# A change to a kernel

A Trainium2 kernel in raw Bass. Each change is traced through the code before it is run; then its result is given, and at the end why.

## The inputs

From the reference program:

~~~python
kernel_name = 'mk_gnn_resnorm_d4_gnn_r8_2a2450'
~~~

The reference program's inputs, by name, type and shape:

~~~text
x: float32 [3750, 128]
src: int32 [123750]
dst: int32 [123750]
edge_attr_10: float32 [123750, 10]
edge_attr_4: float32 [123750, 4]
edge_type_32: int32 [123750]
edge_weight: float32 [123750]
edge_weight1: float32 [123750, 1]
node_vec1: float32 [3750, 1]
L0_gnn_basis1: float32 [8, 128, 128]
L0_gnn_coeff1: float32 [32, 8]
L0_gnn_bias1: float32 [128]
L0_gnn_basis2: float32 [8, 128, 128]
L0_gnn_coeff2: float32 [32, 8]
L0_gnn_bias2: float32 [128]
L1_gnn_weight: float32 [128, 128]
L1_gnn_bias: float32 [128]
L2_gnn_W1: float32 [128, 128]
L2_gnn_as1: float32 [8, 16]
L2_gnn_ad1: float32 [8, 16]
L2_gnn_b1: float32 [128]
L2_gnn_W2: float32 [128, 128]
L2_gnn_as2: float32 [8, 16]
L2_gnn_ad2: float32 [8, 16]
L2_gnn_b2: float32 [128]
L3_gnn_W_sc0: float32 [32, 32]
L3_gnn_W_sc1: float32 [32, 32]
L3_gnn_W_l10: float32 [32, 32]
L3_gnn_W_l11: float32 [32, 32]
L3_gnn_W_l20: float32 [64, 32]
L3_gnn_W_l21: float32 [64, 32]
L3_gnn_W_fc1: float32 [10, 100]
L3_gnn_W_fc2: float32 [100, 128]
~~~

## The kernel

This version passes the check below. Parts that the changes do not touch are left out, as marked.

~~~python
# ... lines 1 to 4 stand in the diff
F32 = mybir.dt.float32
BF16 = mybir.dt.bfloat16
I32 = mybir.dt.int32
ALU = mybir.AluOpType
ACT = mybir.ActivationFunctionType
AX_X = mybir.AxisListType.X
DVE_ENGINE = mybir.EngineType.DVE
P = 128
N, E, D = 3750, 123750, 128
REL, BASES = 32, 8
HEADS, CH = 8, 16
MUL, HID, LEN = 32, 100, 10
BLKS = -(-N // P)
NPAD = BLKS * P
LAST = N - (BLKS - 1) * P
ACC = NPAD + P
SLOT_BUFS = 16
PHASES = 3
GRPS = -(-(N + E) // (P * SLOT_BUFS * PHASES)) * PHASES
TILES = SLOT_BUFS * GRPS
SLOTS = TILES * P
EP, EC = 125, 990
assert EP * EC == E
SB = 15
SBATCHES = EC // SB
# ... lines 30 to 36 stand in the diff
    def __init__(self, sem):
        self.sem, self.base = sem, 0
    def at(self, n):
        return self.base + n
    def passed(self, n):
# ... lines 42 to 52 stand in the diff
def stage_memory(nc, ctx, tag):
    def sb(name, shape, dt):
        return ctx.enter_context(nc.sbuf_tensor(f"{tag}_{name}", shape, dt))
    def ps(name, shape, dt):
        return ctx.enter_context(nc.psum_tensor(f"{tag}_{name}", shape, dt))
    return sb, ps
def over_columns(ap, count):
# ... lines 60 to 64 left out
    env.ident = env.keep("ident", [P, P], F32)
    env.ident_bf = env.keep("ident_bf", [P, P], BF16)
    env.iota_bf = env.keep("iota_bf", [P, P], BF16)
    env.iota_row = env.keep("iota_row", [P, P], F32)
    env.above = env.keep("above", [P, P], F32)
    env.below = env.keep("below", [P, P], F32)
    env.ones = env.keep("ones", [P, P], F32)
    env.tile_mask = env.keep("tile_mask", [P, SLOT_BUFS], F32)
    env.head_mask = env.keep("head_mask", [P, HEADS], F32)
    env.head_sel = env.keep("head_sel", [P, HEADS], F32)
    env.head_sel_t = env.keep("head_sel_t", [HEADS, P], F32)
    env.head_rows = env.keep("head_rows", [P, P], F32)
    env.tile_sel = env.keep("tile_sel", [P, SLOT_BUFS], F32)
    env.other_tile = env.keep("other_tile", [P, SLOT_BUFS], F32)
    env.first_idx = env.keep("first_idx", [P, FIRSTS], I32)
    env.x = env.keep("x", [P, BLKS + 1, D], F32)
    env.stats = env.keep("stats", [P, BLKS, 6], F32)
    env.mean = env.keep("mean", [P, BLKS], F32)
    env.spread = env.keep("spread", [P, BLKS], F32)
    env.rstd = env.keep("rstd", [P, BLKS], F32)
    env.eps = env.keep("eps", [P, 1], F32)
    env.src_idx = env.keep("src_idx", [P, TILES + PHASES * SLOT_BUFS], I32)
    env.dst_rel = env.keep("dst_rel", [P, TILES + SLOT_BUFS], F32)
    env.win = env.keep("win", [1, 2 + TILES], I32)
    env.idx_stage = env.keep("idx_stage", [P, SLOT_BUFS], I32)
    env.tab_idx = env.keep("tab_idx", [P, TILES + SLOT_BUFS], I32, env.till_last)
    env.w = env.keep("w", [P, TILES + SLOT_BUFS], F32, env.till_last)
    env.w1 = env.keep("w1", [P, TILES + SLOT_BUFS], F32, env.till_last)
    env.start = env.keep("start", [P, TILES + SLOT_BUFS], F32, env.till_last)
# ... lines 94 to 96 left out
        sb, ps = stage_memory(nc, ctx, "setup")
        pt = ps("pt", [P, 512], F32)
        block = ctx.enter_context(nc.Block())
# ... lines 100 to 145 left out
        def _(pe):
            pe.wait_ge(consts.sem, 3)
            pe.transpose(pt[0:HEADS, 0:P], env.head_sel[:, :], env.ident[:, :]).then_inc(sel_t.sem, 1)
        @block.sync
        def _(sp):
            sp.dma_start(env.x[:, 0:BLKS - 1, :],
                         inp["x"][0:(BLKS - 1) * P, :].rearrange("(b p) f -> p b f", p=P)).then_inc(x_in.sem, 16)
            sp.wait_ge(zeroed.sem, 1)
            sp.dma_start(env.x[0:LAST, BLKS - 1, :], inp["x"][(BLKS - 1) * P:N, :]).then_inc(x_in.sem, 16)
            sp.wait_ge(x_in.sem, 32)
# ... lines 156 to 165 left out
def sort_edges(env, inp, records, relation_layers, weights_dram, table):
    assert P == 128
    nc = env.nc
    with ExitStack() as ctx:
        sb, ps = stage_memory(nc, ctx, "sort")
# ... lines 171 to 201 left out
                sp.dma_start(tile[:, :], inp[name].rearrange("(p c) -> p c", c=EC)).then_inc(s["loaded"], 16)
            sp.dma_start(w1_in[:, :], inp["edge_weight1"].rearrange("(p c) o -> p (c o)", c=EC)).then_inc(s["loaded"], 16)
        relation_weights(env, relation_layers, weights_dram, load_edges)
        with ExitStack() as inner:
            cnt = inner.enter_context(nc.psum_tensor("sort_cnt", [P, 512], F32))
# ... lines 207 to 291 left out
            def _(act):
                table_on_act(act)
# ... lines 294 to 319 left out
        before = sb("before", [EP, SB], F32)
        slot_i = sb("slot_i", [EP, 3, SB], I32)
        rows = sb("rows", [EP, 2, SB], I32)
# ... lines 323 to 331 left out
        block = ctx.enter_context(nc.Block())
# ... lines 333 to 335 left out
        def _(sp):
            sp.dma_start(ea_in[:, :, :], inp["edge_attr_4"].rearrange("(p c) k -> p c k", c=EC)).then_inc(s["attr_in"], 16)
            sp.dma_start(len_in[:, :, :], inp["edge_attr_10"].rearrange("(p c) k -> p c k", c=EC)).then_inc(s["attr_in"], 16)
# ... lines 339 to 444 left out
        sb, ps = stage_memory(nc, ctx, "reload")
# ... lines 446 to 450 left out
        block = ctx.enter_context(nc.Block())
        @block.sync
        def _(sp):
            sp.dma_start(rec[:, :, :], records.rearrange("(p q) k -> p q k", p=P)).then_inc(got, 16)
        @block.vector
        def _(dve):
            dve.memset(dst[:, TILES:], 0.0)
            dve.wait_ge(got, 16)
            dve.tensor_copy(dst[:, 0:TILES], rec[:, :, R_DST]).then_inc(dst_ready, 1)
            dve.tensor_copy(env.win[:, 2:], rec[0:1, :, R_DST])
            dve.tensor_copy(env.src_idx[:, 0:TILES], rec[:, :, R_SRC])
            dve.tensor_copy(env.tab_idx[:, 0:TILES], rec[:, :, R_TAB])
            dve.wait_ge(wide, 1)
            dve.tensor_tensor(env.dst_rel[:, 0:TILES], dst[:, 0:TILES], base[:, 0:TILES], ALU.subtract)
            dve.tensor_copy(env.first_idx[:, :], firsts[:, 0:FIRSTS])
        @block.scalar
        def _(act):
            act.wait_ge(got, 16)
            act.copy(env.w[:, 0:TILES], rec[:, :, R_W])
            act.copy(env.w1[:, 0:TILES], rec[:, :, R_W1])
            act.copy(env.start[:, 0:TILES], rec[:, :, R_START])
        @block.tensor
        def _(pe):
            pe.wait_ge(dst_ready, 1)
            assert FIRSTS * P == 1024
            for half in range(2):
                cols = slice(half * 512, half * 512 + 512)
                pe.matmul(base[:, cols], env.ones[0:1, :], dst[0:1, cols], start=True, stop=True)
            for j in range(FIRSTS):
                mm = pe.matmul(firsts[:, j:j + 1], dst[0:1, j * P:(j + 1) * P], env.ones[0:1, 0:1], start=True, stop=True)
            mm.then_inc(wide, 1)
def relation_weights(env, layers, weights_dram, early_loads):
    nc = env.nc
    cols = 512
    halves = 2
    chunks = D * D // cols // halves
    groups = chunks // 4
    parts = halves * len(layers)
    with ExitStack() as ctx:
        sb, ps = stage_memory(nc, ctx, "relw")
# ... lines 491 to 494 left out
        s = {n: env.sig(f"relw_{n}").sem for n in ("loaded", "zeroed", "mixed", "copied")}
        stored = [env.sig(f"relw_stored{h}").sem for h in range(2)]
        assert parts * REL == P
        block = ctx.enter_context(nc.Block())
# ... lines 499 to 506 left out
        def _(dve):
            dve.memset(coeff_t[:, :], 0.0).then_inc(s["zeroed"], 1)
            copy_out(dve, dve.tensor_copy, 1)
        @block.scalar
        def _(act):
            copy_out(act, act.copy, 0)
        @block.tensor
        def _(pe):
            pe.wait_ge(s["loaded"], 32 * parts)
            for c in range(chunks):
                if c >= 4 and c % 4 == 0:
                    pe.wait_ge(s["copied"], c)
                pe.matmul(mix_ps[c % 4][:, :], coeff_t[:, :], basis_sb[:, c * cols:(c + 1) * cols], start=True,
                          stop=True).then_inc(s["mixed"], 1)
# ... lines 521 to 541 left out
    cols = 512
# ... lines 543 to 551 left out
    rows = table.rearrange("(n r) f -> n (r f)", r=REL)
# ... lines 553 to 577 left out
        pe.sem_inc(s["turned"], 1)
# ... lines 579 to 589 left out
def second_table(env, weights_dram, table, hidden, bias):
    nc = env.nc
    cols = 512
    chunks = REL * D // cols
    with ExitStack() as ctx:
        sb, ps = stage_memory(nc, ctx, "table2")
# ... lines 596 to 602 left out
        rows = table.rearrange("(n r) f -> n (r f)", r=REL)
        block = ctx.enter_context(nc.Block())
# ... lines 605 to 621 left out
        def _(dve):
            dve.sem_inc(s["out_dve"], 2)
            with dve.Fori(0, BLKS // 2) as i:
                for h in range(2):
                    blk = i * 2 + h
                    dve.wait_ge(stored[h], i * 16 + 16)
                    for c in range(1, chunks, 2):
                        dve.wait_ge(s["made"], blk * chunks + (2 * chunks + c + 1))
                        dve.tensor_copy(row[:, h, c * cols:(c + 1) * cols], out_ps[c % 4][:, :]).then_inc(s["out_dve"], 1)
        @block.tensor
        def _(pe):
            pe.sem_inc(s["made"], 2 * chunks)
# ... lines 634 to 644 left out
        def _(sp):
            sp.dma_start(bias_sb[:, :], bias.rearrange("(f o) -> f o", o=1)).then_inc(s["bias_in"], 16)
            sp.dma_start(weights[:, :, :], weights_dram.rearrange("r (d f) -> d r f", d=D)).then_inc(s["weights_in"], 16)
            for h in range(2):
                sp.sem_inc(stored[h], 16)
            with sp.Fori(0, BLKS // 2) as i:
                for h in range(2):
                    blk = i * 2 + h
                    sp.wait_ge(s["out_act"], blk * (chunks // 2) + (chunks // 2 + 2))
                    sp.wait_ge(s["out_dve"], blk * (chunks // 2) + (chunks // 2 + 2))
# ... lines 655 to 673 stand in the diff
        skip_runtime_bounds_check_because="sorted destinations are node numbers")[1]
def one_hots_on_act(act, env, tile, count, dist, hot, made, made_at, ready, ready_at):
    if ready_at is not None:
        act.wait_ge(ready, ready_at)
    for k in range(count):
        last = act.activation(dist[:, k, :], env.iota_row[:, :], ACT.Abs, scale=-1.0, bias=env.dst_rel[:, bass.ds(tile + k, 1)])
    last.then_inc(made, 1)
    act.wait_ge(made, made_at)
    act.activation(hot, dist[:, 0:count, :], ACT.Relu, scale=-1.0, bias=1.0).then_inc(ready, count)
# ... lines 683 to 756 stand in the diff
        sb, ps = stage_memory(nc, ctx, tag)
        mem = memory(sb, ps)
# ... lines 759 to 762 left out
        names = ("x_staged", "turned", "prepared", "applied", "used")
        sig = {n: env.sig(f"node_{n}") for n in names}
        s = {n: v.sem for n, v in sig.items()}
        v = {n: v.at for n, v in sig.items()}
        block = ctx.enter_context(nc.Block())
        @block.scalar
        def _(act):
            def stage_x(blk, h):
                act.copy(x_now[:, h, :], env.x[:, bass.ds(blk, 1), :]).then_inc(s["x_staged"], 1)
# ... lines 772 to 801 left out
        def _(dve):
            dve.sem_inc(s["used"], 2)
            with dve.Fori(0, BLKS // 2) as i:
                for h in range(2):
                    blk = i * 2 + h
                    dve.wait_ge(s["applied"], blk + v["applied"](3))
                    use(dve, mem, blk, h, out_ps[h]).then_inc(s["used"], 1)
        turns = BLKS + 1 if from_x else 0
        for n, count in (("x_staged", turns), ("turned", turns), ("prepared", BLKS), ("applied", BLKS + 2),
                         ("used", BLKS + 2)):
            sig[n].passed(count)
def add_and_measure(env, dve, mem, blk, h, update, scale=None, bias_row=None):
# ... lines 814 to 823 left out
def normalize(env, tag, store=None):
# ... lines 825 to 828 left out
        def _(act):
            act.wait_ge(measured.sem, measured.at(1))
            act.activation(env.rstd[:, :], env.rstd[:, :], ACT.Sqrt, bias=env.eps[:, 0:1]).then_inc(rooted.sem, 1)
# ... lines 832 to 854 left out
            def _(sp):
                sp.wait_ge(normed.sem, normed.at(BLKS))
                count = store(sp, stored.sem)
                sp.wait_ge(stored.sem, stored.at(16 * count))
                stored.passed(16 * count)
# ... lines 860 to 875 left out
        acc = ctx.enter_context(env.nc.sbuf_tensor("rel_acc", [P, 1, ACC], F32))
# ... lines 877 to 882 left out
    sig = env.sig("small_loaded")
    with env.nc.Block() as block:
        @block.sync
        def _(sp):
            for to, frm in pairs:
                sp.dma_start(to, frm, allow_slow_non_contiguous=True).then_inc(sig.sem, 16)
            sp.wait_ge(sig.sem, sig.at(16 * len(pairs)))
# ... lines 890 to 903 left out
def gcn_layer(env, inp, x_in, side):
    nc = env.nc
    with ExitStack() as ctx:
        acc = ctx.enter_context(nc.sbuf_tensor("gcn_acc", [P, 2, ACC], F32))
        weight = ctx.enter_context(nc.sbuf_tensor("gcn_weight", [P, D], F32))
# ... lines 909 to 913 left out
        with ExitStack() as inner:
            deg_ps = inner.enter_context(nc.psum_tensor("gcn_deg", [P, 512], F32))
# ... lines 916 to 918 left out
            def _(pe):
                for b in range(BLKS):
                    mm = pe.matmul(deg_ps[:, b:b + 1], acc[0:1, 1, b * P:(b + 1) * P], env.ones[0:1, 0:1], start=True,
                                   stop=True)
                mm.then_inc(turned, 1)
            @block.vector
            def _(dve):
                dve.wait_ge(turned, 1)
                dve.tensor_scalar(dinv[:, :], deg_ps[:, 0:BLKS], 1.0, None, ALU.max).then_inc(floored, 1)
                dve.wait_ge(rooted, 1)
                dve.reciprocal(dinv[:, :], dinv[:, :])
            @block.scalar
            def _(act):
                act.wait_ge(floored, 1)
                act.activation(dinv[:, :], dinv[:, :], ACT.Sqrt).then_inc(rooted, 1)
# ... lines 934 to 944 left out
def project_nodes(env, tag, from_x, prepare, weights, width, table, scale=None):
    nc = env.nc
    with ExitStack() as ctx:
        rows = ctx.enter_context(nc.sbuf_tensor(f"{tag}_rows", [P, BLKS, width], F32))
# ... lines 949 to 961 left out
        sig = env.sig("table_stored")
        with nc.Block() as block:
            @block.sync
            def _(sp):
                sp.dma_start(table.rearrange("(b p) f -> p b f", p=P), rows[:, :, :]).then_inc(sig.sem, 16)
                sp.wait_ge(sig.sem, sig.at(16))
# ... lines 968 to 971 left out
        sb, ps = stage_memory(nc, ctx, tag)
# ... lines 973 to 977 left out
        turn_ps, score_ps = ps("turn", [P, 512], F32), ps("score", [P, 512], F32)
        sig = {n: env.sig(f"att_{n}") for n in ("turned", "copied", "scored")}
        block = ctx.enter_context(nc.Block())
        @block.tensor
        def _(pe):
            pe.transpose(turn_ps[:, 0:P], combined[:, 0:D], env.ident[:, :]).then_inc(sig["turned"].sem, 1)
            pe.wait_ge(sig["copied"].sem, sig["copied"].at(1))
            pe.matmul(score_ps[:, 0:2 * HEADS], w_t[:, :], per_head[:, :], start=True, stop=True).then_inc(sig["scored"].sem, 1)
        @block.vector
        def _(dve):
            for k in range(2):
                dve.tensor_scalar(per_head[:, k * HEADS:(k + 1) * HEADS], env.head_mask[:, :], att[:, k:k + 1], None, ALU.mult)
            dve.wait_ge(sig["turned"].sem, sig["turned"].at(1))
            dve.tensor_copy(w_t[:, :], turn_ps[:, 0:P]).then_inc(sig["copied"].sem, 1)
            dve.wait_ge(sig["scored"].sem, sig["scored"].at(1))
            dve.tensor_copy(combined[:, D:D + 2 * HEADS], score_ps[:, 0:2 * HEADS])
# ... lines 994 to 1029 left out
        sb, ps = stage_memory(nc, ctx, "crossing")
# ... lines 1031 to 1034 left out
        block = ctx.enter_context(nc.Block())
        @block.tensor
        def _(pe):
            pe.wait_ge(s["by_tile"], 1)
            for half in range(2):
                mm = pe.matmul(fold_ps[0:HEADS, half * 512:half * 512 + 512], env.head_sel[:, :],
                               by_tile[:, half * 512:half * 512 + 512], start=True, stop=True)
            mm.then_inc(s["folded"], 1)
# ... lines 1043 to 1054 left out
def first_scores(env, tag, table, first_dst):
    nc = env.nc
    width = D + 2 * HEADS
    with ExitStack() as ctx:
        sb, ps = stage_memory(nc, ctx, tag)
        rows = sb("rows", [P, FIRSTS, width], F32)
        spread = sb("spread", [P, FIRSTS, SLOT_BUFS, HEADS], F32)
        out_ps = ps("out", [P, 512], F32)
        sig = {n: env.sig(f"first_{n}") for n in ("gathered", "spread", "turned")}
        block = ctx.enter_context(nc.Block())
        @block.gpsimd
        def _(pool):
            for j in range(FIRSTS):
                pool.indirect_dma_start(rows[:, j, :], None, table,
                                        bass.IndirectOffsetOnAxis(ap=env.first_idx[:, j:j + 1], axis=0)
                                        ).then_inc(sig["gathered"].sem, 16)
        @block.vector
        def _(dve):
            dve.wait_ge(sig["gathered"].sem, sig["gathered"].at(16 * FIRSTS))
            for j in range(FIRSTS):
                last = dve.tensor_tensor(spread[:, j, :, :], over_rows(rows[:, j, D + HEADS:width], SLOT_BUFS),
                                         over_columns(env.tile_sel[:, :], HEADS), ALU.mult)
            last.then_inc(sig["spread"].sem, 1)
            dve.wait_ge(sig["turned"].sem, sig["turned"].at(1))
            dve.tensor_scalar(first_dst[:, :], out_ps[:, 0:HEADS * FIRSTS], -1.0, None, ALU.mult)
        @block.tensor
        def _(pe):
            pe.wait_ge(sig["spread"].sem, sig["spread"].at(1))
            for j in range(FIRSTS):
                mm = pe.matmul(out_ps[:, j * HEADS:(j + 1) * HEADS], spread[:, j, :, :].rearrange("p k h -> p (k h)"),
                               env.head_mask[:, :], start=True, stop=True)
            mm.then_inc(sig["turned"].sem, 1)
        for n, count in (("gathered", 16 * FIRSTS), ("spread", 1), ("turned", 1)):
            sig[n].passed(count)
def attend(env, tag, table, flags, first_dst, acc):
    nc = env.nc
    width = D + 2 * HEADS
    with ExitStack() as ctx:
        sb, ps = stage_memory(nc, ctx, tag)
        rows = sb("rows", [P, PHASES * SLOT_BUFS, width], F32)
# ... lines 1095 to 1110 left out
        p_wide = sb("p_wide", [P, PHASES, SLOT_BUFS, D], F32)
        factor = sb("factor", [P, PHASES, SLOT_BUFS], F32)
        scaled = sb("scaled", [P, 4, HEADS, CH], F32)
        hot = sb("hot", [P, SLOT_BUFS, P], F32)
        dist = sb("dist", [P, 4, P], F32)
        turn_ps = ps("turn", [P, 2, 256], F32)
        p_ps = [ps(f"p{f}", [P, 512], F32) for f in range(PHASES)]
# ... lines 1118 to 1125 stand in the diff
        v = {n: x.at for n, x in sig.items()}
        held = PHASES * SLOT_BUFS
# ... lines 1128 to 1149 stand in the diff
        def _(act):
            def take_scores(g, f, turn):
                four = slice(4 * turn, 4 * turn + 4)
                bufs = slice(f * SLOT_BUFS + 4 * turn, f * SLOT_BUFS + 4 * turn + 4)
                if turn == 0:
                    act.wait_ge(s["turned"], g + v["turned"](1))
# ... lines 1156 to 1162 stand in the diff
                act.wait_ge(s["shifted"], g + v["shifted"](1))
                act.activation(numer[:, f, :], score[:, :], ACT.Exp)
                act.activation(factor_row[:, :], drop[:, :], ACT.Exp).then_inc(s["exped"], 1)
                stage_resets(g + 1)
            def keep_numerators(g, f):
                act.wait_ge(s["p_turned"], g + v["p_turned"](1))
                act.copy(p_col[:, :], p_ps[f][:, 0:P])
                act.copy(factor[:, f, :], factor_ps).then_inc(s["p_ready"], 1)
                act.wait_ge(s["p_ready"], g + v["p_ready"](1))
                for turn in range(4):
                    act.copy(p_wide[:, f, 4 * turn:4 * turn + 4, :].rearrange("p k (h c) -> p (k h) c", c=CH),
                             over_columns(p_col[:, 4 * turn * HEADS:4 * (turn + 1) * HEADS], CH)).then_inc(s["wide_ready"], 1)
            def build(g, turn):
                act.wait_ge(s["multiplied"], g * SLOT_BUFS + v["multiplied"](held - SLOT_BUFS + 4 * turn + 4))
                to = slice(turn % 4 * 4, turn % 4 * 4 + 4)
# ... lines 1178 to 1185 stand in the diff
            for g in range(2):
                for turn in range(4):
# ... lines 1188 to 1190 left out
            with act.Fori(0, GRPS // PHASES) as i:
# ... lines 1192 to 1205 left out
        def _(dve):
            def softmax_step(g, step):
                cols = bass.ds(g * P, P)
# ... lines 1209 to 1218 left out
                    dve.tensor_tensor(score[:, :], source, neg_dst[:, :], ALU.subtract).then_inc(s["kept"], 1)
# ... lines 1220 to 1227 left out
                    dve.tensor_scalar(ends[:, :], env.tile_mask[:, :], so_far[:, P - 1:P], None, ALU.mult).then_inc(s["ends_ready"], 1)
# ... lines 1229 to 1249 left out
                    dve.tensor_tensor(score[:, :], score[:, :], largest[:, :], ALU.subtract).then_inc(s["shifted"], 1)
# ... lines 1251 to 1255 left out
            dve.sem_inc(s["kept"], 1)
# ... lines 1257 to 1270 left out
                        dve.wait_ge(s["multiplied"], tile + v["multiplied"](held - 1))
# ... lines 1272 to 1280 left out
        def _(pe):
            def turn_scores(g, f):
                pe.wait_ge(s["scores_staged"], g * 4 + v["scores_staged"](4))
                pe.wait_ge(s["kept"], g + v["kept"](1))
                for k in range(2):
                    mm = pe.transpose(turn_ps[:, k, 0:P], scores[:, f, k, :, :].rearrange("p k h -> p (k h)"), env.ident[:, :])
# ... lines 1287 to 1305 left out
            with pe.Fori(0, GRPS // PHASES) as i:
                for f in range(PHASES):
                    g, next_f = i * PHASES + f, (f + 1) % PHASES
                    pe.wait_ge(s["p_ready"], g + v["p_ready"](1))
                    for k in range(SLOT_BUFS):
                        tile, j, bank = g * SLOT_BUFS + k, k % 4, sums[(f * SLOT_BUFS + k) % 3]
# ... lines 1312 to 1322 left out
                        pe.wait_ge(s["hot_ready"], tile + v["hot_ready"](1))
                        pe.wait_ge(s["added"], tile + v["added"](1))
                        pe.matmul(bank[:, 0, 0:P], scaled[:, j, :, :].rearrange("p h c -> p (h c)"), hot[:, k, :], start=True,
# ... lines 1326 to 1339 stand in the diff
        def _(dve):
            dve.tensor_scalar(acc[:, 1, 0:NPAD], acc[:, 1, 0:NPAD], 1e-30, None, ALU.max)
            dve.drain()
            dve.reciprocal(acc[:, 1, 0:NPAD], acc[:, 1, 0:NPAD])
            dve.drain()
            dve.tensor_tensor(acc[:, 0, 0:NPAD], acc[:, 0, 0:NPAD], acc[:, 1, 0:NPAD], ALU.mult)
def run_flags(env, ctx):
    def sb(name, shape, dt=F32):
        return ctx.enter_context(env.nc.sbuf_tensor(f"flags_{name}", shape, dt))
# ... lines 1349 to 1352 left out
def gat_layer(env, inp, flags):
    nc = env.nc
    width = D + 2 * HEADS
    table = nc.dram_tensor("gat_table", (NPAD, width), F32, kind="Internal").ap()
    with ExitStack() as ctx:
        def sb(name, shape, dt=F32):
            return ctx.enter_context(nc.sbuf_tensor(f"gat_{name}", shape, dt))
# ... lines 1360 to 1362 left out
        acc = sb("acc", [P, 2, ACC])
# ... lines 1364 to 1428 left out
def convolve(env, tag, table, records, fc1, w2, acc):
# ... lines 1430 to 1432 left out
    with ExitStack() as ctx:
        sb, ps = stage_memory(nc, ctx, tag)
        rec = sb("rec", [P, TILES + SLOT_BUFS, REC], F32)
        rows = sb("rows", [P, SLOT_BUFS, D], F32)
        hot = sb("hot", [P, 8, P], F32)
# ... lines 1438 to 1443 left out
        lens_ps = ps("lens_ps", [P, 512], F32)
        hidden_ps = ps("hidden_ps", [P, 512], F32)
# ... lines 1446 to 1452 stand in the diff
        def attr(tile, m):
            return rec[:, bass.ds(tile, 1), R_EA + m:R_EA + m + 1].rearrange("p o k -> p (o k)")
        @block.sync
        def _(sp):
            sp.dma_start(rec[:, 0:TILES, :], records.rearrange("(p q) k -> p q k", p=P)).then_inc(s["loaded"], 16)
            with sp.Fori(0, GRPS) as g:
                for k in range(SLOT_BUFS):
                    sp.wait_ge(landed[k].sem, g * 16 + landed[k].at(16))
                    sp.sem_inc(s["arrived"], 1)
# ... lines 1462 to 1468 stand in the diff
                act.copy(lens[:, u, :, :], rec[:, bass.ds(octet * 8, 8), R_LEN:REC]).then_inc(s["lens_staged"], 1)
            def keep_lens(octet, u):
                act.wait_ge(s["lens_turned"], octet + 1)
                act.copy(lens_t[:, u, :], lens_ps[0:8 * LEN, u * P:(u + 1) * P]).then_inc(s["lens_ready"], 1)
            def activate(turn, h):
                act.wait_ge(s["hidden_made"], turn + 1)
                act.activation(hidden[:, h, :, :].rearrange("p k e -> p (k e)"), hidden_ps[0:HID, :], ACT.Silu,
                               scale=1.0 / math.sqrt(LEN)).then_inc(s["hidden_ready"], 1)
            def build(g, turn):
                act.wait_ge(s["multiplied"], g * SLOT_BUFS + (SLOT_BUFS - 8 + 4 * turn + 4))
                to = slice(turn % 2 * 4, turn % 2 * 4 + 2)
                one_hots_on_act(act, env, g * SLOT_BUFS + 4 * turn, 2, dist, hot[:, to, :], s["dist_ready"], g * 4 + (turn + 1),
                                s["hot_ready"], None if turn == 0 else g * 8 + 2 * turn)
                for k in range(4 * turn, 4 * turn + 4):
                    j, tile = k % SLOT_BUFS, g * SLOT_BUFS + k
                    act.wait_ge(s["arrived"], tile + 1)
                    by_block = rows[:, j, :].rearrange("p (b u) -> p b u", b=4)
                    for m in range(3):
# ... lines 1487 to 1494 stand in the diff
            stage_lens(1, 1)
            keep_lens(0, 0)
            activate(0, 0)
            build(0, 0)
            with act.Fori(0, GRPS) as g:
                for t in range(4):
                    if t % 2 == 0:
                        octet, u = g * 2 + t // 2, t // 2
                        keep_lens(octet + 1, 1 - u)
                        stage_lens(octet + 2, u)
# ... lines 1505 to 1512 stand in the diff
                dve.tensor_scalar(hot[:, j, :], env.iota_row[:, :], env.dst_rel[:, bass.ds(tile, 1)], None,
                                  ALU.is_equal).then_inc(s["hot_dve"], 1)
            build(2, 2)
            build(3, 3)
            dve.memset(rec[:, TILES:, :], 0.0).then_inc(s["tail_zeroed"], 1)
            dve.memset(acc[:, :, :], 0.0)
            for j in range(4):
                dve.memset(sums[j][:, :], 0.0)
            dve.drain().then_inc(s["added"], 2)
            dve.wait_ge(s["loaded"], 16)
            with dve.Fori(0, GRPS) as g:
                starts = window_starts(env, g, late=2)
                for k in range(SLOT_BUFS):
# ... lines 1526 to 1531 left out
                    dve.tensor_tensor(message[:, j, D:].rearrange("p (i m u) -> p m i u", i=2, m=3),
                                      rows_attr[:, k % 8, :, :].rearrange("p m (i u) -> p m i u", i=2), w_parts,
                                      ALU.mult).then_inc(s["message_ready"], 1)
# ... lines 1535 to 1538 left out
                    window = acc[:, :, bass.ds(starts[k], P)]
# ... lines 1540 to 1593 left out
def tensor_layer(env, inp, records, out):
    nc = env.nc
    table = nc.dram_tensor("tensor_table", (NPAD, D), F32, kind="Internal").ap()
    with ExitStack() as ctx:
        def sb(name, shape):
            return ctx.enter_context(nc.sbuf_tensor(f"tp_{name}", shape, F32))
# ... lines 1600 to 1605 left out
            def _(dve):
                dve.memset(attr[:, :], 0.0)
# ... lines 1608 to 1611 left out
        acc = ctx.enter_context(nc.sbuf_tensor("tp_acc", [P, 3, ACC], F32))
# ... lines 1613 to 1617 left out
        def apply(pe, mem, h, x_t, out):
            pe.matmul(out[:, 0:D], x_t, w_out[:, 0, :], start=True, stop=False)
            for i in range(3):
                mm = pe.matmul(out[:, 0:D], mem["sums"][:, h, i, :], w_out[:, 1 + i, :], start=False, stop=i == 2)
# ... lines 1622 to 1626 left out
def build(nc, inp, out):
    with ExitStack() as ctx:
        till_last = ctx.enter_context(ExitStack())
        env = Env(nc, ctx, till_last)
        records = nc.dram_tensor("records", (SLOTS, REC), F32, kind="Internal").ap()
        x_table = nc.dram_tensor("x_table", (NPAD, D), F32, kind="Internal").ap()
        relation_rows = nc.dram_tensor("relation_table", (NPAD * REL, D), F32, kind="Internal").ap()
# ... lines 1634 to 1647 stand in the diff
    from concourse import mybir as _mybir
    from concourse.bass_utils import run_bass_kernel_spmd as _run
    nc = _bacc.Bacc("TRN2", target_bir_lowering=False, num_devices=1)
    arrays, inp = {}, {}
    for name, value in inputs.items():
        a = _np.ascontiguousarray(value)
        arrays[f"in_{name}_dram"] = a
        inp[name] = nc.dram_tensor(f"in_{name}_dram", a.shape, _mybir.dt.from_np(a.dtype), kind="ExternalInput").ap()
# ... lines 1656 to 1659 left out
~~~

## The check

Each version is built for the chip and then run in the instruction-level simulator with its race detector on. The run must end, and the outputs must be finite and agree with the reference within bounds. A version can fail by a data race, a semaphore race, a deadlock, NaN or inf, wrong values, a read of memory that it has not written, or a refusal by the build. The simulator fills memory that was never written with NaN and refuses most reads of bytes that still belong to an earlier tile. The race detector takes semaphore waits and drains, with what follows from them, as order. Queue order serves between TensorE's matmuls and transposes, except in the row-tile case below; on another engine it does not order a compute instruction's write after an earlier compute instruction's read, whatever the distance. It also counts as data races, when nothing orders them, two engines on one PSUM bank and 32-partition quadrant, reads included; two matmuls from different row tiles of one tiling mode into one bank and quadrant; and two Pool instructions in which different Q7 cores both read or both write the same 16 partitions, the cores being counted from each operand's start partition. A wait on an engine's compute instruction covers its earlier compute instructions. Most reads of SBUF or PSUM bytes last written under another tensor's name are refused, padding included.

## Change 1, to the kernel above

~~~diff
--- before.py
+++ after.py
@@ -1,4 +1,4 @@
-from contextlib import ExitStack
+from contextlib import ExitStack, contextmanager
 import math
 import concourse.bass as bass
 from concourse import mybir
@@ -30,7 +30,9 @@
 REC = 20
 R_SRC, R_TAB, R_DST, R_W, R_W1, R_START, R_EA, R_LEN = 0, 1, 2, 3, 4, 5, 6, 10
 FIRSTS = -(-TILES // P)
-AHEAD = 3
+USED = -(-(N + E) // P)
+BANKS = 6
+HOTS = 6
 BIG = 1e30
 EPS = 1e-5
 class Signal:
@@ -42,11 +44,19 @@
         self.base += n
 class Env:
     def __init__(self, nc, ctx, till_last):
-        self.nc, self.ctx, self.till_last, self.signals = nc, ctx, till_last, {}
+        self.nc, self.ctx, self.till_last, self.signals, self.scope = nc, ctx, till_last, {}, 0
     def sig(self, name):
         if name not in self.signals:
-            self.signals[name] = Signal(self.ctx.enter_context(self.nc.semaphore(name)))
+            self.signals[name] = Signal(self.nc.alloc_semaphore(name=f"{name}_{self.scope}"))
         return self.signals[name]
+    @contextmanager
+    def own_signals(self):
+        held = set(self.signals)
+        self.scope += 1
+        yield
+        used = [n for n in self.signals if n not in held]
+        self.nc.clear_and_free_semaphores([self.signals.pop(n).sem for n in used])
+        self.nc.all_engine_barrier()
     def keep(self, name, shape, dt, ctx=None):
         t = (ctx or self.ctx).enter_context(self.nc.sbuf_tensor(name, shape, dt))
         return t
@@ -655,19 +665,14 @@
                     sp.dma_start(rows[bass.ds(blk * P, P), :], row[:, h, :]).then_inc(stored[h], 16)
             for h in range(2):
                 sp.wait_ge(stored[h], 16 * (BLKS // 2) + 16)
-def gather_program(pool, env, table, bufs, landed, free, free_at, staged, staged_at):
-    with pool.Fori(0, GRPS) as g:
-        for k in range(SLOT_BUFS):
-            if k % 4 == 0:
-                pool.wait_ge(staged, g * 4 + staged_at(k // 4 + 1))
-                pool.wait_ge(free, g * SLOT_BUFS + free_at(k + 4))
-                pool.sem_inc(env.sig("dma_turn").sem, 1)
-            pool.indirect_dma_start(bufs[:, k, :], None, table,
-                                    bass.IndirectOffsetOnAxis(ap=env.idx_stage[:, k:k + 1], axis=0)
-                                    ).then_inc(landed[k].sem, 16)
-def stage_indices(act, env, idx, g, turn, staged):
-    cols = slice(4 * turn, 4 * turn + 4)
-    act.copy(env.idx_stage[:, cols], idx[:, bass.ds(g * SLOT_BUFS + 4 * turn, 4)]).then_inc(staged, 1)
+def gather_rows(pool, env, table, idx, bufs, landed, free, free_at, count=TILES):
+    depth = bufs.shape[1]
+    for t in range(count):
+        if t >= depth:
+            pool.wait_ge(free, free_at(t - depth + 1))
+        pool.indirect_dma_start(bufs[:, t % depth, :], None, table,
+                                bass.IndirectOffsetOnAxis(ap=idx[:, t:t + 1], axis=0)
+                                ).then_inc(landed[t % len(landed)].sem, 16)
 def window_starts(env, g, late=0):
     return env.nc.values_load_multi_w_load_instructions(
         env.win[0:1, bass.ds(g * SLOT_BUFS + (2 - late), SLOT_BUFS)], engines=[DVE_ENGINE], min_val=0, max_val=N,
@@ -683,74 +688,71 @@
 def sum_over_slots(env, tag, idx, table, weight, acc, degree=False, side=None):
     nc = env.nc
     parts = 2 if degree else 1
+    depth = 24
     with ExitStack() as ctx:
         sb, ps = stage_memory(nc, ctx, tag)
-        rows = sb("rows", [P, SLOT_BUFS, D], F32)
-        hot = sb("hot", [P, 4, P], F32)
-        sums = [ps(f"sums{j}", [P, 512], F32) for j in range(4)]
-        landed = [env.sig(f"landed{k}") for k in range(SLOT_BUFS)]
-        names = ("idx_staged", "hot_ready", "multiplied", "added")
+        rows = sb("rows", [P, depth, D], F32)
+        hot = sb("hot", [P, HOTS, P], F32)
+        sums = [ps(f"sums{j}", [P, 512], F32) for j in range(BANKS)]
+        landed = [env.sig(f"landed{k}") for k in range(depth)]
+        names = ("hot_ready", "multiplied", "added")
         sig = {n: env.sig(f"sum_{n}") for n in names}
         s = {n: v.sem for n, v in sig.items()}
         v = {n: v.at for n, v in sig.items()}
         side_act, side_pe, side_dve, side_dve_first = side(sb, ps) if side else [lambda *of: None] * 4
+        groups = range(GRPS if side else -(-USED // SLOT_BUFS))
         block = ctx.enter_context(nc.Block())
+        def tiles(g):
+            return range(g * SLOT_BUFS, min(USED, (g + 1) * SLOT_BUFS))
         @block.gpsimd
         def _(pool):
-            gather_program(pool, env, table, rows, landed, s["multiplied"], v["multiplied"], s["idx_staged"],
-                           v["idx_staged"])
-        @block.scalar
-        def _(act):
-            for turn in range(4):
-                stage_indices(act, env, idx, 0, turn, s["idx_staged"])
-            with act.Fori(0, GRPS) as g:
-                side_act(act, g)
-                for turn in range(4):
-                    act.wait_ge(s["multiplied"], g * SLOT_BUFS + v["multiplied"](SLOT_BUFS + 4 * turn + 4))
-                    stage_indices(act, env, idx, g + 1, turn, s["idx_staged"])
+            gather_rows(pool, env, table, idx, rows, landed, s["multiplied"], v["multiplied"], USED)
+        if side:
+            @block.scalar
+            def _(act):
+                for g in groups:
+                    side_act(act, g)
         @block.vector
         def _(dve):
-            def build(tile, j):
-                c = bass.ds(tile, 1)
-                dve.tensor_scalar(hot[:, j, :], env.iota_row[:, :], env.dst_rel[:, c], weight[:, c], ALU.is_equal,
-                                  ALU.mult).then_inc(s["hot_ready"], 1)
+            def build(t):
+                dve.tensor_scalar(hot[:, t % HOTS, :], env.iota_row[:, :], env.dst_rel[:, t:t + 1], weight[:, t:t + 1],
+                                  ALU.is_equal, ALU.mult).then_inc(s["hot_ready"], 1)
             side_dve_first(dve)
             dve.memset(acc[:, :, :], 0.0)
-            dve.drain().then_inc(s["added"], 4)
-            for t in range(AHEAD):
-                build(t, t)
-            with dve.Fori(0, GRPS) as g:
+            if degree:
+                for bank in sums:
+                    dve.memset(bank[:, P:2 * P], 0.0)
+            dve.drain().then_inc(s["added"], BANKS)
+            for t in range(HOTS - 1):
+                build(t)
+            for g in groups:
                 starts = window_starts(env, g)
-                for k in range(SLOT_BUFS):
-                    tile = g * SLOT_BUFS + k
-                    if k == SLOT_BUFS // 2:
-                        side_dve(dve, g)
-                    build(tile + AHEAD, (k + AHEAD) % 4)
-                    dve.wait_ge(s["multiplied"], g * SLOT_BUFS + v["multiplied"](SLOT_BUFS + k + 1))
-                    dve.wait_ge(s["added"], g * SLOT_BUFS + v["added"](k + 4))
-                    window = acc[:, :, bass.ds(starts[k], P)]
-                    dve.tensor_tensor(window, window, sums[k % 4][:, 0:parts * P].rearrange("p (a n) -> p a n", a=parts),
+                for t in tiles(g):
+                    if t + HOTS - 1 < USED:
+                        build(t + HOTS - 1)
+                    dve.wait_ge(s["multiplied"], v["multiplied"](t + 1))
+                    dve.wait_ge(s["added"], v["added"](t + BANKS))
+                    window = acc[:, :, bass.ds(starts[t % SLOT_BUFS], P)]
+                    dve.tensor_tensor(window, window, sums[t % BANKS][:, 0:parts * P].rearrange("p (a n) -> p a n", a=parts),
                                       ALU.add).then_inc(s["added"], 1)
+                side_dve(dve, g)
         @block.tensor
         def _(pe):
-            pe.sem_inc(s["multiplied"], SLOT_BUFS)
-            with pe.Fori(0, GRPS) as g:
-                for k in range(SLOT_BUFS):
-                    j = k % 4
-                    if k == SLOT_BUFS // 4:
-                        side_pe(pe, g)
-                    pe.wait_ge(landed[k].sem, g * 16 + landed[k].at(16))
-                    pe.wait_ge(s["hot_ready"], g * SLOT_BUFS + v["hot_ready"](k + 1))
-                    pe.wait_ge(s["added"], g * SLOT_BUFS + v["added"](k + 1))
-                    mm = pe.matmul(sums[j][:, 0:P], rows[:, k, :], hot[:, j, :], start=True, stop=True)
+            for g in groups:
+                for t in tiles(g):
+                    bank = sums[t % BANKS]
+                    pe.wait_ge(landed[t % depth].sem, landed[t % depth].at(16 * (t // depth + 1)))
+                    pe.wait_ge(s["hot_ready"], v["hot_ready"](t + 1))
+                    pe.wait_ge(s["added"], v["added"](t + 1))
                     if degree:
-                        mm = pe.matmul(sums[j][:, P:2 * P], env.ones[:, :], hot[:, j, :], start=True, stop=True)
-                    mm.then_inc(s["multiplied"], 1)
-        for n, count in (("idx_staged", 4 * GRPS + 4), ("hot_ready", TILES + AHEAD), ("multiplied", TILES + SLOT_BUFS),
-                         ("added", TILES + 4)):
+                        pe.matmul(bank[0:1, P:2 * P], env.ones[:, 0:1], hot[:, t % HOTS, :], start=True, stop=True)
+                    pe.matmul(bank[:, 0:P], rows[:, t % depth, :], hot[:, t % HOTS, :], start=True,
+                              stop=True).then_inc(s["multiplied"], 1)
+                side_pe(pe, g)
+        for n, count in (("hot_ready", USED), ("multiplied", USED), ("added", USED + BANKS)):
             sig[n].passed(count)
-        for k in range(SLOT_BUFS):
-            landed[k].passed(16 * GRPS)
+        for k in range(depth):
+            landed[k].passed(16 * len(range(k, USED, depth)))
 def per_node_block(env, tag, from_x, prepare, apply, use, memory):
     nc = env.nc
     with ExitStack() as ctx:
@@ -1118,8 +1120,8 @@
         small_ps = ps("small", [P, 512], F32)
         fold_ps, spread_ps, factor_ps = (small_ps[:, k * SLOT_BUFS:(k + 1) * SLOT_BUFS] for k in range(3))
         sums = [ps(f"sums{j}", [P, 2, 256], F32) for j in range(3)]
-        landed = [env.sig(f"landed{k}") for k in range(SLOT_BUFS)]
-        names = ("idx_staged", "arrived", "scores_staged", "turned", "kept", "ends_ready", "folded", "chained", "spread", "shifted",
+        landed = [env.sig(f"landed{k}") for k in range(PHASES * SLOT_BUFS)]
+        names = ("arrived", "scores_staged", "turned", "kept", "ends_ready", "folded", "chained", "spread", "shifted",
                  "exped", "p_turned", "p_ready", "wide_ready", "dist_ready", "hot_ready", "scaled_ready", "multiplied", "added")
         sig = {n: env.sig(f"attend_{n}") for n in names}
         s = {n: x.sem for n, x in sig.items()}
@@ -1128,22 +1130,13 @@
         block = ctx.enter_context(nc.Block())
         @block.gpsimd
         def _(pool):
-            with pool.Fori(0, GRPS // PHASES) as i:
-                for f in range(PHASES):
-                    for k in range(SLOT_BUFS):
-                        if k % 4 == 0:
-                            g = i * PHASES + f
-                            pool.wait_ge(s["idx_staged"], g * 4 + v["idx_staged"](k // 4 + 1))
-                            pool.wait_ge(s["multiplied"], g * SLOT_BUFS + v["multiplied"](k + 4))
-                            pool.sem_inc(env.sig("dma_turn").sem, 1)
-                        pool.indirect_dma_start(rows[:, f * SLOT_BUFS + k, :], None, table,
-                                                bass.IndirectOffsetOnAxis(ap=env.idx_stage[:, k:k + 1], axis=0)
-                                                ).then_inc(landed[k].sem, 16)
+            gather_rows(pool, env, table, env.src_idx, rows, landed, s["multiplied"],
+                        lambda n: v["multiplied"](held + n))
         @block.sync
         def _(sp):
-            with sp.Fori(0, GRPS) as g:
-                for k in range(SLOT_BUFS):
-                    sp.wait_ge(landed[k].sem, g * 16 + landed[k].at(16))
+            with sp.Fori(0, GRPS // PHASES) as i:
+                for k in range(held):
+                    sp.wait_ge(landed[k].sem, i * 16 + landed[k].at(16))
                     sp.sem_inc(s["arrived"], 1)
             sp.sem_inc(s["arrived"], 2 * SLOT_BUFS)
         @block.scalar
@@ -1156,7 +1149,6 @@
                 act.wait_ge(s["arrived"], g * SLOT_BUFS + v["arrived"](4 * turn + 4))
                 act.copy(scores[:, f, 0, four, :], rows[:, bufs, D:D + HEADS])
                 act.copy(scores[:, f, 1, four, :], rows[:, bufs, D + HEADS:width]).then_inc(s["scores_staged"], 1)
-                stage_indices(act, env, env.src_idx, g + 1, turn, s["idx_staged"])
             def stage_resets(g):
                 act.copy(next_reset[:, :], flags["reset"][:, bass.ds(g * P + 1, P)])
             def exponentials(g, f):
@@ -1178,8 +1170,6 @@
                 one_hots_on_act(act, env, g * SLOT_BUFS + 4 * turn, 4, dist, hot[:, to, :], s["dist_ready"],
                                 g * 4 + v["dist_ready"](turn + 1), s["hot_ready"],
                                 None if turn == 0 else g * SLOT_BUFS + v["hot_ready"](4 * turn))
-            for turn in range(4):
-                stage_indices(act, env, env.src_idx, 0, turn, s["idx_staged"])
             for turn in range(2):
                 build(0, turn)
             stage_resets(0)
@@ -1326,14 +1316,14 @@
                                   stop=True)
                         pe.matmul(bank[:, 1, 0:P], p_wide[:, f, k, :], hot[:, k, :], start=True,
                                   stop=True).then_inc(s["multiplied"], 1)
-        for n, count in (("idx_staged", 4 * GRPS + 12), ("arrived", TILES + 2 * SLOT_BUFS), ("scores_staged", 4 * GRPS + 8), ("turned", GRPS + 1 + PHASES),
+        for n, count in (("arrived", TILES + 2 * SLOT_BUFS), ("scores_staged", 4 * GRPS + 8), ("turned", GRPS + 1 + PHASES),
                          ("kept", GRPS + 2), ("ends_ready", GRPS + 1), ("folded", GRPS + 1), ("chained", GRPS + 1),
                          ("spread", GRPS + 1), ("shifted", GRPS + 1), ("exped", GRPS + 1), ("p_turned", GRPS + 1),
                          ("p_ready", GRPS + 1), ("wide_ready", 4 * GRPS + 4), ("dist_ready", 4 * GRPS + 2), ("hot_ready", TILES + 8), ("scaled_ready", TILES),
                          ("multiplied", TILES + held), ("added", TILES + 1)):
             sig[n].passed(count)
-        for k in range(SLOT_BUFS):
-            landed[k].passed(16 * GRPS)
+        for k in range(held):
+            landed[k].passed(16 * (GRPS // PHASES))
 def divide_sums(env, acc):
     with env.nc.Block() as block:
         @block.vector
@@ -1446,7 +1436,7 @@
         w_ps = [ps(f"w{j}", [P, 2, 256], F32) for j in range(2)]
         sums = [ps(f"sums{j}", [P, 512], F32) for j in range(4)]
         landed = [env.sig(f"landed{k}") for k in range(SLOT_BUFS)]
-        names = ("loaded", "arrived", "tail_zeroed", "idx_staged", "lens_staged", "lens_turned", "lens_ready", "hidden_made",
+        names = ("loaded", "arrived", "tail_zeroed", "lens_staged", "lens_turned", "lens_ready", "hidden_made",
                  "hidden_ready", "w_made", "dist_ready", "hot_ready", "hot_dve", "rows_ready", "message_ready", "multiplied", "added")
         s = {n: env.sig(f"conv_{n}").sem for n in names}
         block = ctx.enter_context(nc.Block())
@@ -1462,7 +1452,7 @@
             sp.sem_inc(s["arrived"], 4)
         @block.gpsimd
         def _(pool):
-            gather_program(pool, env, table, rows, landed, s["multiplied"], lambda n: n, s["idx_staged"], lambda n: n)
+            gather_rows(pool, env, table, env.src_idx, rows, landed, s["multiplied"], lambda n: SLOT_BUFS + n)
         @block.scalar
         def _(act):
             def stage_lens(octet, u):
@@ -1487,8 +1477,6 @@
                         last = act.activation(rows_attr[:, k % 8, m, :].rearrange("p (i u) -> p i u", i=2),
                                               by_block[:, 0:m + 2:m + 1, :], ACT.Identity, scale=attr(tile, 1 + m))
                     last.then_inc(s["rows_ready"], 1)
-            for turn in range(4):
-                stage_indices(act, env, env.src_idx, 0, turn, s["idx_staged"])
             act.wait_ge(s["loaded"], 16)
             act.wait_ge(s["tail_zeroed"], 1)
             stage_lens(0, 0)
@@ -1505,8 +1493,6 @@
                     act.wait_ge(s["w_made"], g * (SLOT_BUFS // 2) + (2 * t + 2))
                     activate(g * 4 + (t + 1), (t + 1) % 2)
                     build(g, t + 1)
-                    act.wait_ge(s["multiplied"], g * SLOT_BUFS + (SLOT_BUFS + 4 * t + 4))
-                    stage_indices(act, env, env.src_idx, g + 1, t, s["idx_staged"])
         @block.vector
         def _(dve):
             def build(tile, j):
@@ -1634,14 +1620,17 @@
         weights_dram = nc.dram_tensor("relation_weights", (2 * REL, D * D), F32, kind="Internal").ap()
         setup(env, inp)
         relation_layers = [(inp["L0_gnn_basis1"], inp["L0_gnn_coeff1"]), (inp["L0_gnn_basis2"], inp["L0_gnn_coeff2"])]
-        sort_edges(env, inp, records, relation_layers, weights_dram, relation_rows)
+        with env.own_signals():
+            sort_edges(env, inp, records, relation_layers, weights_dram, relation_rows)
         load_sorted(env, records)
         relational_layer(env, inp, weights_dram, relation_rows, x_table)
         flags = run_flags(env, till_last)
         gcn_layer(env, inp, x_table, segment_flags(env, flags))
-        gat_layer(env, inp, flags)
+        with env.own_signals():
+            gat_layer(env, inp, flags)
         till_last.close()
-        tensor_layer(env, inp, records, out)
+        with env.own_signals():
+            tensor_layer(env, inp, records, out)
 def kernel(**inputs):
     import numpy as _np
     import concourse.bacc as _bacc
~~~

### Trace

1. The diff in order.
 - Constants: `AHEAD` goes; `USED`, `BANKS = 6`, `HOTS = 6` arrive.
 - `Env.sig` uses `alloc_semaphore`; `own_signals` clears and frees the names made inside it, then runs a barrier.
 - `gather_program` and `stage_indices` give way to an unrolled `gather_rows`, which reads `idx[:, t:t+1]` directly.
 - `sum_over_slots`: 24 row slots, 6 hot slots, 6 PSUM banks, 24 `landed` semaphores, unrolled loops, the degree matmul cut to one row, side calls moved.
 - `attend`: 48 `landed`, a static gather, no `idx_staged`.
 - `convolve`: a static gather; a `multiplied` wait on ScalarE goes.
 - `build`: sorting, gat and tensor layers are wrapped in `own_signals`.

2. Numbers. N+E = 127500 and P*16*3 = 6144, so 21*3 = 63 groups and TILES = 1008. USED = 997. `tiles(62)` is 992..996; the other groups have 16 tiles. The no-side group count is ceil(997/16) = 63. The last `window_starts` reads columns 994..1009 of `win`, whose width is 1010, so it stays inside.

3. Do tiles 997..1007 hold any needed record? `win` takes partition 0 of each tile as the start of a 128-node window, so tiles hold sorted runs. There are 127500 items, and 997 tiles hold 127616. The placement lines are left out; dense ranks fit everything printed.

4. Row slots in the sum. Gather t >= 24 waits `free_at(t - 24 + 1)`. PE has no preset now, and tile n raises `multiplied` to n+1. t = 24 waits 1 (tile 0), t = 500 waits 477 (tile 476), and t = 996 waits 973 (tile 972). Each is the former reader of that slot. PE waits `landed[t % 24]` at 16*(t//24+1): 16 for t = 0, 32 for t = 24, 672 for t = 996. Could two DMAs be in flight on one semaphore? The later one needs the earlier tile's matmul, which came after the landed wait. That meets the Trainium skill's DMA page rule of one semaphore per in-flight slot. `passed` counts 42 for k <= 12 and 41 otherwise, matching the issues.

5. Hot slots. Builds 0..4 come first, then iteration t builds t+5 into slot (t-1)%6. Its former reader is tile t-1, and iteration t-1 already waited `multiplied`(t). t = 0 fills fresh slot 5. The last build is 996, at t = 991; the total is 997 and `passed` says USED. PE waits `hot_ready`(t+1), the increment of exactly that build.

6. Banks. The drain gives `added` 6. PE waits t+1: satisfied for t = 0..5, and t = 6 needs 7, the add of tile 0 from bank 0. DVE waits t+6, the add of tile t-1, which orders overlapping windows in `acc`. Its other wait, `multiplied`(t+1), keeps DVE off the bank until both matmuls have finished, since the increment sits on the second. The total is 997+6, as passed.

7. Degree now writes only `bank[0:1, P:2*P]`, while the add reads 128 partitions. Are partitions 1..127 defined? `dve.memset(bank[:, P:2 * P], 0.0)` writes every bank before the drain, and PE waits on that drain. The row matmul has `start=True`, then the row-sum matmul has `start=True`. The Trainium skill's PSUM page says the flag clears bits over the bank, not data, so the zeros and row 0 remain. Both matmuls contract 128 partitions, so no different row tiles arise. The printed consumer reads `acc[0:1, 1, ...]`, row 0 only.

8. Side calls moved to group ends. Can they form a cycle? DVE tiles(g) need PE tiles(g), and PE tiles(g) need DVE builds and earlier adds. Only after these does each engine reach side(g). At g = 0 both cross tile 15 before the sides; ScalarE runs nothing else. At g = 62 the same holds after five tiles. DVE builds up to five tiles ahead, so no PE tile of g waits for `side_dve(g)`. The side bodies are left out.

9. PSUM space: 6 banks plus the side's. Eight exist, so the side may take two. Its allocations are left out, and no overflow can be shown. SBUF growth in this stage is 4 KiB of rows and 1 KiB of hot; the total cannot be formed.

10. Attend. The gather waits `v["multiplied"](48 + t - 47)`, that is t+1. The printed counts (`held` extra in `passed`) imply a preset of 48, so t = 48 waits 49: tile 0 is done. The last, t = 1007, waits 1008: tile 959. SP takes 48 landings per trip over 21 trips, 1008 in order, and `landed` passes 16*21. Names 0..23 carry their base from earlier sums; 24..47 start at zero in the scope. No ScalarE wait disappeared with index staging.

11. Convolve. `free_at(n) = 16+n` with preset 16: t = 16 waits 17, tile 0. The removed ScalarE wait was `multiplied` at g*16+16+4t+4. Did it guard `dist`, which ScalarE rereads and rewrites? The loop calls `build(g, t + 1)` with turns 1..4; turn 4 waits `hot_ready` at g*8+8, which covers four Relus of two. Only the initial `build(0, 0)` has None. `dist` closes.

12. Did it guard `rows_attr` or `hot`? `build` keeps its own wait: with preset 16 it covers all tiles before g*16+4*turn-4. Tiles 4*turn..4*turn+3 reuse slots of 4*turn-8..4*turn-5, all inside. `hidden[(t+1)%2]` is held by `w_made`; `lens_t[1-u]` by the previous `activate`, whose `hidden_made` wait passed turn 2*octet. `lens[u]` is held by the `lens_turned` wait of `keep_lens`. The removal exposes none of these.

13. Indices. `src_idx` and `tab_idx` are written under those names in the reload block up to TILES, and gathers stop at 996 or 1007. The same static column form is used in `first_scores`.

14. `own_signals`. Could a clear meet a live wait? It follows the layer's last Block, and a barrier follows the clear. The Block's end is what orders stage tensors being reused without further waits. Names held earlier are not cleared, so `landed0..23` keep value and base together. Names popped after sorting restart with base 0 on a cleared semaphore. Whether a name is repeated with the same scope suffix depends on lines left out.

15. Weighing. No printed count fails, and each removed wait is either replaced by one still present or no longer needed, since index staging is gone. The riskiest new access is DVE's 128-partition read of the degree columns, closed by `dve.memset(bank[:, P:2 * P], 0.0)` and the drain. Remaining doubt lies in the unseen side's PSUM banks and in the semaphore clears. The forecast is a pass.

Verdict before the run: it passes the check (chance of passing: 73 in 100).

### Result

The version passed the check. It also gave the right result on a Trainium2 chip.

## Why change 1 passed

A near version failed with a semaphore race:

~~~text
SemaphoreRace: Pool (I-59379) increments semaphore 148:landed0 from 2032 to 2048 and is not ordered after SP (I-63325)'s wait for it >= 2032, which can be met by Pool (I-59331) (incremented it to 2032) and also by this update: on hardware the wait may pass after either.
~~~

From that version to this one (the hunks that bear on the fault; 3 others are left out):

~~~diff
--- before.py
+++ after.py
@@ -1113,5 +1121,5 @@
         fold_ps, spread_ps, factor_ps = (small_ps[:, k * SLOT_BUFS:(k + 1) * SLOT_BUFS] for k in range(3))
         sums = [ps(f"sums{j}", [P, 2, 256], F32) for j in range(3)]
-        landed = [env.sig(f"landed{k}") for k in range(SLOT_BUFS)]
+        landed = [env.sig(f"landed{k}") for k in range(PHASES * SLOT_BUFS)]
         names = ("arrived", "scores_staged", "turned", "kept", "ends_ready", "folded", "chained", "spread", "shifted",
                  "exped", "p_turned", "p_ready", "wide_ready", "dist_ready", "hot_ready", "scaled_ready", "multiplied", "added")
@@ -1127,7 +1135,7 @@
         @block.sync
         def _(sp):
-            with sp.Fori(0, GRPS) as g:
-                for k in range(SLOT_BUFS):
-                    sp.wait_ge(landed[k].sem, g * 16 + landed[k].at(16))
+            with sp.Fori(0, GRPS // PHASES) as i:
+                for k in range(held):
+                    sp.wait_ge(landed[k].sem, i * 16 + landed[k].at(16))
                     sp.sem_inc(s["arrived"], 1)
             sp.sem_inc(s["arrived"], 2 * SLOT_BUFS)
@@ -1315,6 +1323,6 @@
                          ("multiplied", TILES + held), ("added", TILES + 1)):
             sig[n].passed(count)
-        for k in range(SLOT_BUFS):
-            landed[k].passed(16 * GRPS)
+        for k in range(held):
+            landed[k].passed(16 * (GRPS // PHASES))
 def divide_sums(env, acc):
     with env.nc.Block() as block:
~~~

The easiest place to break is `attend`. Its `rows` hold 48 tiles, and `gather_rows` makes gather t wait only for the matmul of tile t-48, with `landed[t % len(landed)]` as its semaphore.

The near version had 16 `landed` semaphores for those 48 slots. Gathers 0, 16 and 32 could all raise `landed0` with no wait between them. The message fits: Pool raises `landed0` from 2032 to 2048, unordered after SP's wait for 2032. The values fit gather 16 against SP's wait for tile 0 if the base is 2016, which is three sums of 672; that base rests partly on left-out calls.

`landed = [env.sig(f"landed{k}") for k in range(PHASES * SLOT_BUFS)]` gives each slot its own semaphore. The next increment of one is then gather t+48, which waits `multiplied` for tile t. That tile's matmul reads what ScalarE staged after `arrived`, raised by SP behind its `landed` wait, so the increment is ordered after the wait. SP's `range(held)` loop and `passed(16 * (GRPS // PHASES))` match 21 landings per semaphore.

The race rule comes from the message. The Trainium skill's "DMA: Bandwidth & Descriptors" gives the hardware ground: one semaphore per in-flight slot. The chip run of this version was right; the near version was not run on a chip.

The trace in hindsight. The forecast was right, but the deciding point was only half argued. Step 4 stated the rule of one semaphore per in-flight slot and applied it to the 24-deep sum. Step 10 had the right counts for `attend` (48 semaphores, 21 trips, t = 48 waits 49) but never asked whether a later gather could raise a semaphore while ordered neither after SP's wait nor after the increments that the wait counted. Step 15 named the degree columns as the riskiest access instead.

Step 3 assumed dense placement, step 9 left the side's banks open, and step 14 took the Block's end as ordering and left name reuse open; all rested on left-out lines or a guess. The pass settles these doubts for the checker, and the chip's right result agrees.

To carry over. When a gather loop becomes free to run as deep as its row buffers, compare that depth with the number of completion semaphores. Each in-flight slot that is waited for by itself needs its own, and the next increment must be ordered after the previous wait or after the increments that this wait counted.
